# Earlier load of the next token block in the feed-forward stage, with a separate buffer for the deferred projection's residual rows

A Trainium2 kernel in Tile, reviewed for correctness before it was run.

## The reference

~~~python
import numpy as np
import jax
import jax.numpy as jnp
def _softmax(x, axis=-1):
    return jax.nn.softmax(x, axis=axis)
def _gelu(x):
    return jax.nn.gelu(x, approximate=True)
def _silu(x):
    return jax.nn.silu(x)
def _sigmoid(x):
    return jax.nn.sigmoid(x)
def _layernorm(x, axis=-1, eps=1e-05):
    m = jnp.mean(x, axis=axis, keepdims=True)
    v = jnp.var(x, axis=axis, keepdims=True)
    return (x - m) / jnp.sqrt(v + eps)
def _scatter_add(tgt, idx, src, axis=0):
    return tgt.at[idx].add(src)
def _segment_sum(src, seg, n):
    return jax.ops.segment_sum(src, seg, n)
kernel_name = 'mk_sandwich_d1_jaxref_r4_7a4c79'
def setup_inputs(seed: int=0):
    np.random.seed(seed)
    _w = jnp.asarray
    def _L0_attn_setup():
        import jax, jax.numpy as jnp
        import numpy as np
        B, N, D = (8, 256, 256)
        H = 16
        HD = D // H
        key = jax.random.key(seed)
        ks = jax.random.split(key, 5)
        s = 0.02
        return {'x': jax.random.normal(ks[0], (B, N, D), dtype=jnp.float32), 'w_attn': jax.random.normal(ks[1], (D, 3 * D), dtype=jnp.float32) * s, 'b_attn': jnp.zeros((3 * D,), dtype=jnp.float32), 'w_proj': jax.random.normal(ks[2], (D, D), dtype=jnp.float32) * s, 'b_proj': jnp.zeros((D,), dtype=jnp.float32)}
    _L0_attn_in = _L0_attn_setup()
    def _L0_ffn_setup():
        import jax, jax.numpy as jnp
        import numpy as np
        D_IN, D_HID = (256, 1024)
        def _ternary(key, shape):
            return jax.random.randint(key, shape, -1, 2).astype(jnp.float32)
        def _tlin(x, w, s):
            return jnp.einsum('bsi,oi->bso', x, w) * s
        key = jax.random.key(seed)
        ks = jax.random.split(key, 12)
        inv = lambda fan: 1.0 / np.sqrt(fan).astype(np.float32)
        return {'x': jax.random.normal(ks[0], (4, 512, D_IN), dtype=jnp.float32), 'w1_w': _ternary(ks[1], (D_HID, D_IN)), 'w1_s': jax.random.uniform(ks[2], (D_HID,), dtype=jnp.float32) * inv(D_IN), 'w2_w': _ternary(ks[3], (D_HID, D_IN)), 'w2_s': jax.random.uniform(ks[4], (D_HID,), dtype=jnp.float32) * inv(D_IN), 'h1_w': _ternary(ks[5], (D_HID, D_HID)), 'h1_s': jax.random.uniform(ks[6], (D_HID,), dtype=jnp.float32) * inv(D_HID), 'h2_w': _ternary(ks[7], (D_HID, D_HID)), 'h2_s': jax.random.uniform(ks[8], (D_HID,), dtype=jnp.float32) * inv(D_HID), 'w3_w': _ternary(ks[9], (D_IN, D_HID)), 'w3_s': jax.random.uniform(ks[10], (D_IN,), dtype=jnp.float32) * inv(D_HID)}
    _L0_ffn_in = _L0_ffn_setup()
    _d = {'L0_attn_x': _L0_attn_in['x'], 'L0_attn_w_attn': _L0_attn_in['w_attn'], 'L0_attn_b_attn': _L0_attn_in['b_attn'], 'L0_attn_w_proj': _L0_attn_in['w_proj'], 'L0_attn_b_proj': _L0_attn_in['b_proj'], 'L0_ffn_w1_w': _L0_ffn_in['w1_w'], 'L0_ffn_w1_s': _L0_ffn_in['w1_s'], 'L0_ffn_w2_w': _L0_ffn_in['w2_w'], 'L0_ffn_w2_s': _L0_ffn_in['w2_s'], 'L0_ffn_h1_w': _L0_ffn_in['h1_w'], 'L0_ffn_h1_s': _L0_ffn_in['h1_s'], 'L0_ffn_h2_w': _L0_ffn_in['h2_w'], 'L0_ffn_h2_s': _L0_ffn_in['h2_s'], 'L0_ffn_w3_w': _L0_ffn_in['w3_w'], 'L0_ffn_w3_s': _L0_ffn_in['w3_s']}
    _x0 = _d['L0_attn_x']
    _d['L0_attn_x'] = jax.random.normal(jax.random.fold_in(jax.random.key(seed), 1), (1, 4096, 256), dtype=_x0.dtype)
    del _x0
    return _d
def reference(L0_attn_x, L0_attn_w_attn, L0_attn_b_attn, L0_attn_w_proj, L0_attn_b_proj, L0_ffn_w1_w, L0_ffn_w1_s, L0_ffn_w2_w, L0_ffn_w2_s, L0_ffn_h1_w, L0_ffn_h1_s, L0_ffn_h2_w, L0_ffn_h2_s, L0_ffn_w3_w, L0_ffn_w3_s):
    def _L0_attn_ref(x, w_attn, b_attn, w_proj, b_proj):
        import jax, jax.numpy as jnp
        import numpy as np
        B, N, D = (8, 256, 256)
        H = 16
        HD = D // H
        b, n, d = x.shape
        hd = d // H
        scale = hd ** (-0.5)
        qkv = x @ w_attn + b_attn
        q, k, v = jnp.split(qkv, 3, axis=-1)
        q = q.reshape(b, n, H, hd).transpose(0, 2, 1, 3)
        k = k.reshape(b, n, H, hd).transpose(0, 2, 1, 3)
        v = v.reshape(b, n, H, hd).transpose(0, 2, 1, 3)
        logits = jnp.einsum('bhqd,bhkd->bhqk', q, k) * scale
        causal = jnp.tril(jnp.ones((n, n), dtype=bool))
        logits = jnp.where(causal[None, None, :, :], logits, -jnp.inf)
        weights = jax.nn.softmax(logits, axis=-1)
        out = jnp.einsum('bhqk,bhkd->bhqd', weights, v)
        out = out.transpose(0, 2, 1, 3).reshape(b, n, d)
        return out @ w_proj + b_proj
    def _L0_ffn_ref(x, w1_w, w1_s, w2_w, w2_s, h1_w, h1_s, h2_w, h2_s, w3_w, w3_s):
        import jax, jax.numpy as jnp
        import numpy as np
        D_IN, D_HID = (256, 1024)
        def _ternary(key, shape):
            return jax.random.randint(key, shape, -1, 2).astype(jnp.float32)
        def _tlin(x, w, s):
            return jnp.einsum('bsi,oi->bso', x, w) * s
        h = jax.nn.silu(_tlin(x, w1_w, w1_s)) * _tlin(x, w2_w, w2_s)
        h = jax.nn.gelu(_tlin(h, h1_w, h1_s), approximate=False)
        h = jax.nn.gelu(_tlin(h, h2_w, h2_s), approximate=False)
        return _tlin(h, w3_w, w3_s)
    x = L0_attn_x
    x = x + _layernorm(_L0_attn_ref(_layernorm(x, axis=-1), L0_attn_w_attn, L0_attn_b_attn, L0_attn_w_proj, L0_attn_b_proj), axis=-1)
    x = x + _layernorm(_L0_ffn_ref(_layernorm(x, axis=-1), L0_ffn_w1_w, L0_ffn_w1_s, L0_ffn_w2_w, L0_ffn_w2_s, L0_ffn_h1_w, L0_ffn_h1_s, L0_ffn_h2_w, L0_ffn_h2_s, L0_ffn_w3_w, L0_ffn_w3_s), axis=-1)
    return x
_drawn_inputs = setup_inputs
def setup_inputs(seed=0):
    import zlib
    import numpy as np
    out = dict(_drawn_inputs(seed))
    spreads = {'L0_attn_b_attn': (0.0, 0.1), 'L0_attn_b_proj': (0.0, 0.1)}
    factors = {}
    for name, (base, spread) in spreads.items():
        noise = np.random.default_rng([zlib.crc32(name.encode()), seed]).standard_normal(out[name].shape)
        drawn = base * np.exp(spread * noise) if base else spread * noise
        out[name] = jnp.asarray(drawn.astype(out[name].dtype))
    for name, factor in factors.items():
        out[name] = (out[name] * factor).astype(out[name].dtype)
    return out
~~~

## The kernel before

This version passed the check below.

Parts that the change does not touch are left out, as marked.

~~~python
from collections import deque
from contextlib import ExitStack
from itertools import chain, cycle
import concourse.bass as bass
import concourse.tile as tile
from concourse import mybir
from concourse._compat import with_exitstack
from concourse.masks import make_identity
F32 = mybir.dt.float32
F32R = mybir.dt.float32r
AF = mybir.ActivationFunctionType
ALU = mybir.AluOpType
AX = mybir.AxisListType
PSUM = bass.MemoryType.PSUM
P = 128
QB = 512
NT = QB // P
NEG = -1.0e30
EPS = 1e-5
LAG = 2
LEAD = 3
class Background:
    BESIDE = "beside"
    def __init__(self, beside=lambda: None):
        self.work = deque()
        self.beside = beside
    def piece(self, gen):
        done = next(gen, False)
        while done == self.BESIDE:
            self.beside()
            done = next(gen, False)
        return done
    def add(self, name, gen, size, first=False):
        self.work.insert(0 if first else len(self.work), [name, gen, size])
    def step(self):
        while self.work:
            head = self.work[0]
            head[2] = max(head[2] - 1, 0)
            if self.piece(head[1]) is not False:
                return
            self.work.popleft()
    def pace(self, left):
        for _ in range(-(-sum(size for *_, size in self.work) // left)):
            self.step()
    def finish(self, name=None):
        while self.work and (name is None or any(w[0] == name for w in self.work)):
            self.step()
@with_exitstack
# ... lines 49 to 67 left out
):
    nc = tc.nc
    S, D = x.shape
    F = w1.shape[1]
    H = 16
    HD = D // H
    HW = 32
    VW = HD + 1
    G = H // 4
    NB = S // QB
    DC = D // P
    FC = F // P
    SCALE = HD ** -0.5
    const = ctx.enter_context(tc.tile_pool(name="const", bufs=1))
    xpool = ctx.enter_context(tc.tile_pool(name="xpool", bufs=3))
    scratch = ctx.enter_context(
        tc.tile_pool(name="scratch", bufs=1, space=bass.MemoryType.DRAM)
    )
    stat = ctx.enter_context(tc.tile_pool(name="stat", bufs=3))
    def rows(src, j):
        return src[j * QB : (j + 1) * QB, :].rearrange("(t p) d -> p t d", p=P)
    def load_block(j, src=x):
        t = xpool.tile([P, NT, D], F32, tag="x", name=f"x{j}")
        nc.sync.dma_start(out=t, in_=rows(src, j))
        return t
    x1 = [
        scratch.tile([QB, D], F32, tag=f"x1_{j}", name=f"x1_{j}") for j in range(NB)
    ]
    xb = {j: load_block(j) for j in range(2)}
    flag = ctx.enter_context(tc.tile_pool(name="flag", bufs=1)).tile(
        [1, 1], mybir.dt.int32, tag="flag", name="flag"
    )
    sources = {"w1": w1, "w2": w2, "h1": h1, "h2": h2, "w3": w3}
    rounded = {
        key: scratch.tile(list(src.shape), F32, tag=f"r_{key}", name=f"r_{key}")
        for key, src in sources.items()
    }
    ident = const.tile([P, P], F32, tag="ident", name="ident")
    make_identity(nc, ident)
    neghalf = const.tile([P, NT], F32, tag="neghalf", name="neghalf")
    nc.gpsimd.memset(neghalf, -0.5)
    def layernorm_stats(src, mv, t):
        st = stat.tile([P, nc.vector.BN_STATS_DIM], F32, tag="bn", name="bn")
        nc.vector.bn_stats(st, src)
        nc.vector.bn_aggr(mv[:, t, :], st)
    def mean_of(src, mv, t):
        junk = const.tile([P, D], F32, tag="junk", name="junk")
# ... lines 115 to 117 left out
    def spread_of(src, mv, t):
        junk = const.tile([P, D], F32, tag="junk", name="junk")
# ... lines 120 to 122 left out
    def rstd_of(mv):
        ve = stat.tile([P, NT], F32, tag="ve", name="ve")
        nc.gpsimd.tensor_scalar(ve, mv[:, :, 1], 1.0 / D, EPS, ALU.mult, ALU.add)
        rstd = stat.tile([P, NT], F32, tag="rstd", name="rstd")
        nc.gpsimd.tensor_tensor(rstd, ve, neghalf, ALU.pow)
        return rstd
    def shift_and_scale(dst, src, mv, rstd, t, engine):
        engine.tensor_scalar(
            dst, src, mv[:, t, 0:1], rstd[:, t : t + 1], ALU.add, ALU.mult
        )
    def layernorm_rstd(mv):
        n = mv.shape[1]
        ve = stat.tile([P, n], F32, tag=f"ve{n}", name="ve")
        nc.vector.tensor_scalar_add(ve, mv[:, :, 1], EPS)
        rstd = stat.tile([P, n], F32, tag=f"rstd{n}", name="rstd")
# ... lines 138 to 143 left out
    pieces = ctx.enter_context(tc.tile_pool(name="pieces", bufs=1))
    def piece(tag, name, dtype=F32):
        return pieces.tile([P, QB], dtype, tag=tag, name=name)
    def weight_pieces(key, tags):
        return {
            (c, o): piece(tag, f"{key}_{c}_{o}", F32R) for (c, o), tag in tags.items()
        }
    spare = [f"{t}{i}" for t in ("wqk", "full", "hi", "lo") for i in range(2)]
    TAGS = {key: {(c, o): spare.pop(0) for c in range(DC) for o in range(2)} for key in ("w1", "w2")}
    for key, at in (("h1", 0), ("h2", FC)):
        TAGS[key] = {(c, o): f"k{at + c}_{o}" for o in range(2) for c in range(FC)}
    def load_pieces(src, tiles):
        for (c, o), t in tiles.items():
            nc.sync.dma_start(
                out=t.bitcast(F32), in_=src[c * P : (c + 1) * P, o * QB : (o + 1) * QB]
            )
    wp = const.tile([P, DC, D], F32, tag="wp", name="wp")
    bp = const.tile([P, D], F32, tag="bp", name="bp")
    weighed = [scratch.tile([G, P, QB], F32, tag=f"av_{j}", name=f"avd_{j}") for j in range(NB)]
    inverse = [scratch.tile([H, QB], F32, tag=f"inv_{j}", name=f"invd_{j}") for j in range(NB)]
    PREP, PROJECT, NORM = 26, 28, 12
    def project(j, room):
        last = j == NB - 1
        xj = load_block(j)
        sums = stat.tile([P, H * QB // P], F32, tag="sums", name=f"sums_{j}")
        heads = weighed[j].rearrange("g (h e) n -> (g h) e n", e=HW)
        nc.sync.dma_start(out=sums, in_=heads[:, HD, :].rearrange("h (a n) -> h a n", a=8))
        for _ in range(5 if 1 < j < NB - 1 else 3):
            yield True
        nc.vector.reciprocal(sums, sums)
        yield True
        nc.sync.dma_start(out=inverse[j].rearrange("h (a n) -> (h a) n", a=8), in_=sums)
        oT, inv = room.features(j)
        for c in range(DC):
            mine = slice(8 * c, 8 * (c + 1))
            nc.sync.dma_start(out=oT[:, c, :], in_=heads[mine, 0:HD, :])
            nc.sync.dma_start(
                out=inv[:, c, :],
                in_=inverse[j][mine, None, :].to_broadcast([8, HD, QB]),
            )
        for _ in range(4):
            yield True
        for c in range(DC):
            nc.gpsimd.tensor_tensor(oT[:, c, :], oT[:, c, :], inv[:, c, :], ALU.mult)
            yield True
        for _ in range(2):
            yield True
        y = room.tokens(j)
        mv = stat.tile([P, NT, 2], F32, tag="mv", name=f"mvy_{j}")
        for half in range(0, NT, 2):
            ps = room.bank(f"py_{j}_{half}").rearrange("p (t f) -> p t f", t=2)
            for t in range(2):
                for c in range(DC):
# ... lines 197 to 204 left out
            if last:
                nc.vector.tensor_tensor(
                    y[:, half : half + 2, :],
                    ps,
                    bp[:, None, :].to_broadcast([P, 2, D]),
                    ALU.add,
                )
                for t in range(half, half + 2):
                    layernorm_stats(y[:, t, :], mv, t)
            else:
                nc.scalar.copy(y[:, half : half + 2, :], ps)
                nc.gpsimd.tensor_tensor(
                    y[:, half : half + 2, :],
                    y[:, half : half + 2, :],
                    bp[:, None, :].to_broadcast([P, 2, D]),
                    ALU.add,
                )
            yield True
        if not last:
            for t in range(NT):
                mean_of(y[:, t, :], mv, t)
                yield True
                spread_of(y[:, t, :], mv, t)
                yield True
        rstd = (layernorm_rstd if last else rstd_of)(mv)
        for t in range(NT):
            (normalize if last else shift_and_scale)(
                y[:, t, :], y[:, t, :], mv, rstd, t, nc.gpsimd
            )
            nc.gpsimd.tensor_tensor(y[:, t, :], y[:, t, :], xj[:, t, :], ALU.add)
            yield True
        nc.sync.dma_start(out=rows(x1[j], 0), in_=y)
        yield True
    def norm_block(j, room, done):
        xj = xb[j] = load_block(0, x1[j])
        for _ in range(3):
            yield True
        mv = stat.tile([P, NT, 2], F32, tag="mv", name=f"mvf_{j}")
        for t in range(NT):
            layernorm_stats(xj[:, t, :], mv, t)
            yield True
        rstd = layernorm_rstd(mv)
        xh = room.tokens(j)
        for t in range(NT):
            normalize(xh[:, t, :], xj[:, t, :], mv, rstd, t)
        yield True
        pts = [room.bank(f"ptf_{j}_{c}") for c in range(DC)]
        for c in range(DC):
            for t in range(NT):
                nc.tensor.transpose(
                    pts[c][:, t * P : (t + 1) * P], xh[:, t, c * P : (c + 1) * P], ident
                )
        done(pts)
        yield True
    ALL_ENGINES = {
        mybir.EngineType.PE,
        mybir.EngineType.Pool,
        mybir.EngineType.DVE,
        mybir.EngineType.Activation,
        mybir.EngineType.SP,
    }
    def load_scale(pool, src, tag):
        s = pool.tile([P, FC], F32, tag=tag, name=tag)
        nc.gpsimd.dma_start(out=s, in_=src.rearrange("(c p) -> p c", p=P))
        return s
    s1 = load_scale(const, w1_s, "s1")
    s2 = load_scale(const, w2_s, "s2")
    sh1 = load_scale(const, h1_s, "sh1")
    sh2 = load_scale(const, h2_s, "sh2")
    xT0 = [
        const.tile([P, DC, QB], F32R, tag=f"xT0{p}", name=f"xT0{p}") for p in "hl"
    ]
    with ExitStack() as actx:
        aw = actx.enter_context(tc.tile_pool(name="aw", bufs=1))
        kv = actx.enter_context(tc.tile_pool(name="kv", bufs=1))
        wk2 = actx.enter_context(tc.tile_pool(name="wk2", bufs=2))
        wk1 = actx.enter_context(tc.tile_pool(name="wk1", bufs=1))
        qp = actx.enter_context(tc.tile_pool(name="qp", bufs=3))
        ep = actx.enter_context(tc.tile_pool(name="ep", bufs=5))
        ps_s = actx.enter_context(tc.tile_pool(name="ps_s", bufs=2, space=PSUM))
        ps_av = actx.enter_context(tc.tile_pool(name="ps_av", bufs=1, space=PSUM))
        ps_m = actx.enter_context(tc.tile_pool(name="ps_m", bufs=3, space=PSUM))
        def bank(name):
            return ps_m.tile([P, 512], F32, tag="m", name=name)
        def two_banks(name):
            return ps_s.tile([P, 2, QB], F32, tag="s", name=name)
        class Room:
            def bank(self, name):
                return two_banks(name)[:, 0, :]
            def features(self, j):
                return [wk1.tile([P, DC, QB], F32, tag=t, name=f"{t}o_{j}") for t in ("o", "T")]
            def tokens(self, j):
                return wk1.tile([P, NT, D], F32, tag="y", name=f"y_{j}")
        wqk = [piece(f"wqk{d}", f"wqk{d}") for d in range(DC)]
        for d in range(DC):
            nc.scalar.dma_start(out=wqk[d], in_=w_attn[d * P : (d + 1) * P, 0 : 2 * D])
        wv = aw.tile([P, DC, D], F32, tag="wv", name="wv")
        nc.scalar.dma_start(
            out=wv, in_=w_attn[:, 2 * D : 3 * D].rearrange("(c p) f -> p c f", p=P)
        )
        bv = aw.tile([P, DC], F32, tag="bv", name="bv")
        nc.scalar.dma_start(out=bv, in_=b_attn[2 * D : 3 * D].rearrange("(c p) -> p c", p=P))
        bqk = aw.tile([P, 2 * DC], F32, tag="bqk", name="bqk")
        nc.scalar.dma_start(out=bqk, in_=b_attn[0 : 2 * D].rearrange("(s p) -> p s", p=P))
        nc.vector.tensor_scalar(bqk[:, 0:DC], bqk[:, 0:DC], SCALE, None, ALU.mult)
        two = aw.tile([P, 2], F32, tag="two", name="two")
        nc.vector.tensor_reduce(
            two,
            ident.rearrange("p (i pr e) -> p pr i e", i=2, pr=2)[:, :, :, 0:2],
            AX.XY,
            ALU.add,
        )
        identr = aw.tile([P, P], F32R, tag="identr", name="identr")
        nc.vector.tensor_copy(identr, ident)
        ones = [aw.tile([P, P], F32R, tag=f"ones{pr}", name=f"ones{pr}") for pr in range(2)]
# ... lines 320 to 323 left out
        mask = aw.tile([P, QB], F32, tag="mask", name="mask")
# ... lines 325 to 335 left out
        halves_of = {
            (s, j): scratch.tile([H, 2, 2, HD, QB], F32, tag=f"{s}_{j}", name=f"{s}_{j}")
            for s in "kq"
            for j in range(NB)
        }
        def features(j, s, c, engine):
# ... lines 342 to 353 left out
            nc.scalar.activation(
# ... lines 355 to 357 left out
                bias=bqk[:, i * DC + c : i * DC + c + 1],
                scale=1.0 if i else SCALE,
            )
            hi = piece(f"hi{c % 2}", f"hi{s}_{j}_{c}")
# ... lines 362 to 364 left out
            for half, part in enumerate((hi, lo)):
                for d in range(2):
                    at = (d, half) if i else (half, d)
                    nc.sync.dma_start(
                        out=halves_of[s, j][8 * c : 8 * (c + 1), at[0], at[1]], in_=part
                    )
        def load_rows(tag, name, key, j, h):
            t = (piece if key == "k" else query)(tag, name, F32R)
            nc.sync.dma_start(
                out=t.bitcast(F32),
                in_=halves_of[key, j][h : h + 2].rearrange("h a b d n -> (h a b d) n"),
            )
            return t
        def query(tag, name, dtype):
            return qp.tile([P, QB], dtype, tag=tag, name=name)
        def queries(j, g):
            qT[j, g] = [
                load_rows(f"q{pr}", f"q{pr}_{j}_{g}", "q", j, 4 * g + 2 * pr) for pr in range(2)
            ]
        chunks = [(n, c) for n in range(G * NB) for c in range(n // G + 1)]
        RING = 2 * NB
        kT, asked = {}, [0]
# ... lines 387 to 402 left out
        def prep(j, engine=nc.gpsimd):
            xj = xb[j] if j in xb else load_block(j)
            for _ in range(3):
                yield True
            mv = stat.tile([P, NT, 2], F32, tag="mv", name=f"mv_{j}")
            ahead = j < 2
            for t in range(NT):
                if ahead:
                    layernorm_stats(xj[:, t, :], mv, t)
                else:
                    mean_of(xj[:, t, :], mv, t)
                    yield True
                    spread_of(xj[:, t, :], mv, t)
                yield True
            v_j = kv.tile([P, NT, H * VW + HD], F32, tag=f"v{j}", name=f"v{j}")
# ... lines 418 to 420 left out
            nc.gpsimd.memset(v_heads[:, :, :, HD:VW], 1.0)
            rstd = (layernorm_rstd if ahead else rstd_of)(mv)
            for t in range(NT):
                (normalize if ahead else shift_and_scale)(
                    xj[:, t, :], xj[:, t, :], mv, rstd, t, engine
                )
                yield True
            for _ in range(3):
                yield True
            xT = xTs[j] = wk1.tile([P, DC, QB], F32, tag="T", name=f"xT_{j}")
            ps = two_banks(f"pt_{j}")
            for c in range(DC):
                for t in range(NT):
                    nc.tensor.transpose(
                        ps[:, c, t * P : (t + 1) * P], xj[:, t, c * P : (c + 1) * P], ident
                    )
            nc.scalar.copy(xT, ps)
# ... lines 438 to 459 left out
        def maxima(j, g):
            mcol = mcols[g % 2]
            neg = stat.tile([P, NT, 4], F32, tag="neg", name=f"neg_{j}_{g}")
            for t in range(NT):
                mx = stat.tile([P, 4, NB], F32, tag="mx", name=f"mx_{j}_{g}_{t}")
                for c in range(j + 1):
                    n = QB if c < j else (t + 1) * P
                    yield [(j, g, t, c, pr, n, mx, neg, mcol) for pr in (1, 0)]
        class MaxUnit:
# ... lines 469 to 485 left out
            def finish(self):
                j, g, t, c, pr = self.at
                n = self.n
                for h, ps in self.ps.items():
                    if not self.diagonal:
                        nc.vector.tensor_reduce(
                            self.mx[:, h, c : c + 1], ps[:, 0:n], AX.X, ALU.max
                        )
                        continue
                    nc.vector.tensor_tensor_reduce(
# ... lines 496 to 499 left out
                        scalar=-3.0e38,
                        op0=ALU.add,
                        op1=ALU.max,
                        accum_out=self.mx[:, h, c : c + 1],
                    )
                if not (self.diagonal and pr == 0):
                    return False
                neg, mcol = self.neg, self.mcol
# ... lines 508 to 512 left out
                high = stat.tile([P, NT, 4], F32R, tag="high", name=f"high_{j}_{g}")
# ... lines 514 to 519 left out
            def to_rows(self):
# ... lines 521 to 530 left out
                mrow = wk2.tile([P, QB], F32R, tag="mrow", name=f"mrow_{j}_{g}")
                nc.vector.tensor_copy(mrow, ps)
                mT[j, g] = mrow
        class ScoreUnit:
            def __init__(self, j, g, kt, pr, alone=False):
# ... lines 536 to 538 left out
                self.diagonal = c == j
                self.q0 = tt * P if self.diagonal else 0
                name = f"s_{j}_{g}_{kt}_{pr}"
                if alone:
                    self.ps = [bank(f"{name}_{i}") for i in range(2)]
                else:
                    both = ps_s.tile([P, 2, QB], F32, tag="s", name=name)
                    self.ps = [both[:, i, :] for i in range(2)]
                self.sources = [p[:, None, :] for p in self.ps] if alone else [both]
            def products(self):
                j, g, kt, pr = self.at
# ... lines 550 to 559 left out
            def finish(self):
                j, g, kt, pr = self.at
                q0 = self.q0
                e = ep.tile([P, 2, QB], F32, tag="e", name=f"e_{j}_{g}_{kt}_{pr}")
# ... lines 564 to 580 left out
        class Values:
            def __init__(self):
                self.queue = deque()
                self.av = None
            def add(self, j, g, kt, q0, es, now):
                self.queue.append((now + LAG, j, g, kt, q0, es))
            def step(self, now):
                if not self.queue or self.queue[0][0] > now:
                    return
                _, j, g, kt, q0, es = self.queue.popleft()
                last = NT * (j + 1) - 1
                if self.av is None:
                    self.av = ps_av.tile([P, QB], F32, tag="av", name=f"av_{j}_{g}")
# ... lines 594 to 602 left out
                if kt == last:
                    av_sb = wk1.tile([P, QB], F32, tag="av_sb", name=f"av_sb_{j}_{g}")
                    nc.scalar.copy(av_sb, self.av)
                    self.av = None
                    nc.sync.dma_start(out=weighed[j][g], in_=av_sb)
                    if g == G - 1 and j < NB - 1:
                        bg.add(("project", j), project(j, room), PROJECT)
        mcols = [aw.tile([P, NT, P], F32R, tag=f"mcol{i}", name=f"mcol{i}") for i in range(2)]
        for mcol in mcols:
            nc.gpsimd.memset(mcol.bitcast(F32), 0.0)
        PW = 256
        fit = aw.tile([P, PW], F32, tag="fit", name="fit")
        nc.gpsimd.memset(fit, 1.0)
        def halve_weights():
# ... lines 617 to 621 left out
            ]
            loaded, done = deque(), deque()
            def load(key, at):
                w = wk2.tile([P, PW], F32, tag="wc", name="wc")
                nc.sync.dma_start(out=w, in_=sources[key][at])
                loaded.append(w)
            def store():
                key, at, hi = done.popleft()
                nc.sync.dma_start(out=rounded[key][at], in_=hi.bitcast(F32))
            load(*places[0])
            yield True
            for n, (key, at) in enumerate(places):
                if done:
                    store()
                if n + 1 < len(places):
                    load(*places[n + 1])
                w = loaded.popleft()
                hi = wk2.tile([P, PW], F32R, tag="wh", name="wh")
                nc.gpsimd.tensor_copy(hi, w)
                nc.gpsimd.tensor_tensor(w, w, hi, ALU.subtract)
                nc.gpsimd.tensor_scalar(w, w, 0.0, None, ALU.is_equal)
                nc.gpsimd.tensor_tensor(fit, fit, w, ALU.mult)
                done.append((key, at, hi))
                yield True
            store()
        def count_low():
            col = stat.tile([P, 1], F32, tag="col", name="col")
            nc.vector.tensor_reduce(col, fit, AX.X, ALU.add)
            ps = two_banks("pcol")[:, 0, :]
            nc.tensor.transpose(ps[0:1, 0:P], col, ident)
            total = stat.tile([1, 1], F32, tag="total", name="total")
            nc.vector.tensor_reduce(total, ps[0:1, 0:P], AX.X, ALU.add)
            nc.vector.tensor_scalar(flag, total, float(P * PW), None, ALU.is_lt)
        bg = Background(lambda: unit_beside())
        halving = halve_weights()
        actx.enter_context(tc.manual_schedule(engines=ALL_ENGINES))
        room = Room()
        def first_features(pts):
            for c in range(DC):
                hi, lo = (t[:, c, :] for t in xT0)
                nc.scalar.copy(hi, pts[c])
                nc.vector.tensor_tensor(lo, pts[c], hi, ALU.subtract)
        items = [(j, g) for j in range(NB) for g in range(G)]
        count = [NT * (j + 1) for j, g in items]
        first = [sum(count[:n]) for n in range(len(items) + 1)]
        stream = (pair for item in items for pair in maxima(*item))
        rows_due = deque()
        def issue(unit):
            unit.products()
            done = unit.finish()
            if done is True:
                rows_due.append((now + 4, unit))
            return done
        def rows_of(limit):
            while rows_due and rows_due[0][0] <= limit:
                rows_due.popleft()[1].to_rows()
        ahead, begun_pair, item = [], [], (0, 0)
        def unit_beside():
            j, g = item
            if not begun_pair and 1 <= j < NB - 1 and g < G - 1 and len(ahead) < NT:
                begun_pair.extend(next(stream))
                ahead.append(1)
# ... lines 684 to 686 left out
        W = {}
# ... lines 688 to 690 left out
        for c in range(DC):
# ... lines 692 to 697 left out
            )
        nc.vector.tensor_tensor(bp, bp, ps, ALU.add)
        for j in range(2):
            work = prep(j, (nc.vector, nc.gpsimd)[j])
            while bg.piece(work) is not False:
                pass
            if j == 0:
# ... lines 705 to 712 left out
        for n, (j, g) in enumerate(items):
            if n + 2 < len(items):
                queries(*items[n + 2])
            if g == G - 1 and j + 2 < NB:
                bg.finish(("prep", j + 2))
            if (j, g) == (NB - 2, 0):
                for key in ("w1", "w2"):
                    W[key] = weight_pieces(key, TAGS[key])
                    load_pieces(rounded[key], W[key])
            if (j, g) == (NB - 1, G - 2):
                for _ in halving:
                    pass
                bg.add(("norm", 0), norm_block(0, room, first_features), NORM)
            if (j, g) == (NB - 1, G - 1):
                W["h1"] = weight_pieces("h1", TAGS["h1"])
                load_pieces(rounded["h1"], W["h1"])
# ... lines 729 to 734 left out
            for kt in range(count[n]):
                ask(n, kt)
                if (g, kt) == (0, 2) and j + 2 < NB:
                    bg.add(("prep", j + 2), prep(j + 2), PREP)
                due = begun + (goal - begun) * (kt + 1) // count[n] - issued
                pairs = [next(stream) for _ in range(due)]
# ... lines 741 to 744 left out
                es = [
                    issue(ScoreUnit(j, g, kt, pr, not pairs and next(alone)))
                    for pr in range(2)
                ]
# ... lines 749 to 754 left out
                now += 2
                values.add(j, g, kt, max(kt - NT * j, 0) * P, es, now - 1)
                rows_of(now)
                bg.pace(count[n] - kt + count[n] * max(G - 2 - g, 0))
                if j > 0 and kt % 4 == 2 and kt < NT * j:
                    next(halving, None)
            rows_of(now + 2)
            if n == len(items) - 2:
                count_low()
        while values.queue:
            values.step(now)
            now += 1
        bg.finish()
    def feed_forward(halves):
        parts = 2 if halves else 1
        with ExitStack() as fctx:
            fw = fctx.enter_context(tc.tile_pool(name="fw", bufs=1))
            f1 = fctx.enter_context(tc.tile_pool(name="f1", bufs=1))
            f2 = fctx.enter_context(tc.tile_pool(name="f2", bufs=2))
            hp = fctx.enter_context(tc.tile_pool(name="hp", bufs=2 if halves else 3))
            ps_f = fctx.enter_context(tc.tile_pool(name="ps_f", bufs=6, space=PSUM))
            ps_t = fctx.enter_context(tc.tile_pool(name="ps_t", bufs=2, space=PSUM))
            fctx.enter_context(tc.manual_schedule(engines=ALL_ENGINES))
            def single(ap):
                return ap.bitcast(F32R) if halves else ap
            class Room:
                def bank(self, name):
                    return ps_t.tile([P, QB], F32, tag="t", name=f"{name}_{parts}")
                def features(self, j):
                    return [
                        t for i in range(parts, 3) for t in activations(DC, f"oi{i}_{parts}")
                    ]
                def tokens(self, j):
                    return f1.tile([P, NT, D], F32, tag="y", name=f"yn_{j}_{parts}")
            s3 = fw.tile([P, D], F32, tag="s3", name=f"s3_{parts}")
            nc.gpsimd.dma_start(out=s3, in_=w3_s.partition_broadcast(P))
            w3_r = fw.tile([P, FC, D], F32R, tag="w3", name=f"w3_{parts}")
            w3_sb = w3_r.bitcast(F32)
            room, bg = Room(), Background()
            if halves:
                tiles = {**W, "h2": weight_pieces("h2", TAGS["h2"])}
                load_pieces(rounded["h2"], tiles["h2"])
            nc.sync.dma_start(
                out=w3_sb, in_=(rounded if halves else sources)["w3"].rearrange("(c p) f -> p c f", p=P)
            )
            def weights(key, oc, kc):
                if halves:
                    at = slice(oc % 4 * P, (oc % 4 + 1) * P)
                    return [tiles[key][c, oc // 4][:, at] for c in range(kc)]
                w = f2.tile([P, FC, P], F32, tag="raw", name=f"{key}_{oc}")
                src = sources[key][:, oc * P : (oc + 1) * P]
                nc.sync.dma_start(out=w[:, 0:kc, :], in_=src.rearrange("(c p) f -> p c f", p=P))
                return [w[:, c, :] for c in range(kc)]
            def activations(n, name):
                return [
                    (f1 if halves and n == DC else hp).tile(
                        [P, n, QB], F32, tag=f"h{n}{p}", name=f"{name}{p}"
                    )
                    for p in "hl"[:parts]
                ]
            def settle(dst, c, full):
# ... lines 816 to 819 left out
            def chunk(dst, c, name):
                if not halves:
                    return dst[0][:, c, :]
                return f2.tile([P, QB], F32, tag="full", name=name)
            xTs = {}
            def keep_features(j):
                def done(pts):
                    xT = xTs[j] = activations(DC, f"xTf{parts}_{j}")
                    for c in range(DC):
                        nc.scalar.copy(single(xT[0][:, c, :]), pts[c])
                        if halves:
# ... lines 831 to 835 left out
                            )
                return done
            def linear(key, ocs, src, kc, name, late=0):
                banks = [ps_f.tile([P, QB], F32, tag="f", name=f"{name}_{oc}") for oc in ocs]
                ws = [weights(key, oc, kc) for oc in ocs]
                for cs in filter(len, (range(kc - late), range(kc - late, kc))):
                    for ps, w in zip(banks, ws):
                        for c in cs:
                            for i, part in enumerate(src):
                                nc.tensor.matmul(
# ... lines 846 to 848 left out
                                    start=(c == 0 and i == 0),
                                    stop=(c == kc - 1 and i == parts - 1),
                                )
                        if cs.stop == kc:
                            yield ps
            xTs[0] = [t.bitcast(F32) for t in xT0]
            if not halves:
                xTs[0] = activations(DC, "xTf0")
                nc.vector.tensor_tensor(xTs[0][0], *xT0, ALU.add)
            due = []
            def leave(j, y, mv, ts, rstd):
                for i, t in enumerate(range(ts.start, ts.stop)):
                    nc.vector.tensor_scalar(
                        y[:, t, :], y[:, t, :], mv[:, t, 0:1], rstd[:, i : i + 1],
                        ALU.subtract, ALU.mult,
                    )
                    (nc.vector if (j, t) == (NB - 1, NT - 1) else nc.gpsimd).tensor_tensor(
                        y[:, t, :], y[:, t, :], xb[j][:, t, :], ALU.add
                    )
                nc.sync.dma_start(
                    out=out[j * QB + ts.start * P : j * QB + ts.stop * P, :].rearrange(
                        "(t p) d -> p t d", p=P
                    ),
                    in_=y[:, ts, :],
                )
            for j in range(NB):
                xT = xTs[j]
                ha = activations(FC, f"ha{parts}_{j}")
                if j == 1:
                    bg.add("project", project(NB - 1, room), PROJECT)
                for oc in range(FC):
                    za, = linear("w1", [oc], xT, DC, f"za{parts}_{j}")
                    zb, = linear("w2", [oc], xT, DC, f"zb{parts}_{j}")
                    sl = f2.tile([P, QB], F32, tag="sl", name=f"sl{parts}_{j}_{oc}")
                    nc.scalar.activation(sl, za, AF.Silu, scale=s1[:, oc : oc + 1])
                    h = chunk(ha, oc, f"fa{parts}_{j}_{oc}")
                    nc.vector.scalar_tensor_tensor(
                        h, zb, s2[:, oc : oc + 1], sl, ALU.mult, ALU.mult
                    )
                    settle(ha, oc, h)
                    bg.step()
                if j + 1 < NB:
                    bg.add("norm", norm_block(j + 1, room, keep_features(j + 1)), NORM)
                src = ha
                for layer, (key, sc) in enumerate((("h1", sh1), ("h2", sh2))):
                    hb = activations(FC, f"hb{parts}_{j}_{layer}")
                    ahead = 3 if halves and layer == 0 else 1
                    name = f"z{parts}_{j}_{layer}"
                    for oc, z in enumerate(
                        chain(
                            linear(key, range(ahead), src, FC, name, 3 if ahead > 1 else 0),
                            *(linear(key, [oc], src, FC, name) for oc in range(ahead, FC)),
                        )
                    ):
                        h = chunk(hb, oc, f"fb{parts}_{j}_{layer}_{oc}")
                        nc.scalar.activation(h, z, AF.Gelu, scale=sc[:, oc : oc + 1])
                        settle(hb, oc, h)
                        for _ in range(1 + 2 * (j == 1)):
                            bg.step()
                    src = hb
                bg.finish()
                y = f1.tile([P, NT, D], F32, tag="yf", name=f"yf{parts}_{j}")
                mv = stat.tile([P, NT, 2], F32, tag="mv", name=f"mvo{parts}_{j}")
                def outputs(ts, late=0):
                    banks = {t: ps_f.tile([P, QB], F32, tag="f", name=f"pyf{parts}_{j}_{t}") for t in ts}
                    for cs in filter(len, (range(FC - late), range(FC - late, FC))):
                        for t, ps in banks.items():
                            for c in cs:
                                for i, part in enumerate(src):
                                    nc.tensor.matmul(
                                        ps[:, 0:D],
                                        lhsT=single(part[:, c, t * P : (t + 1) * P]),
                                        rhs=(w3_r if halves else w3_sb)[:, c, :],
                                        start=(c == 0 and i == 0),
                                        stop=(c == FC - 1 and i == parts - 1),
                                    )
                            if cs.stop == FC:
                                yield t, ps
                for t, ps in chain(outputs(range(2), 2), *(outputs([t]) for t in range(2, NT))):
                    nc.vector.tensor_tensor(y[:, t, :], ps[:, 0:D], s3, ALU.mult)
                    layernorm_stats(y[:, t, :], mv, t)
                    if j == NB - 1:
                        one = slice(t, t + 1)
                        due.append((j, y, mv, one, layernorm_rstd(mv[:, one, :])))
                        while len(due) > (t < NT - 1):
                            leave(*due.pop(0))
                if j < NB - 1:
                    leave(j, y, mv, slice(0, NT), layernorm_rstd(mv))
    low = nc.values_load(flag, min_val=0, max_val=1)
# ... lines 938 to 941 left out
def kernel(**inputs):
# ... lines 943 to 960 left out
    args = [
        nc.dram_tensor(k, v.shape, mybir.dt.from_np(v.dtype), kind="ExternalInput").ap()
        for k, v in arrays.items()
    ]
    args.append(nc.dram_tensor("out_0_dram", x.shape[-2:], F32, kind="ExternalOutput").ap())
# ... lines 966 to 970 left out
~~~

## The change

The feed-forward loop should fetch the attention output of block j+1 at the start of block j, so that the layer norm feeding the next block never waits for its load. `norm_block` takes the loaded tile as `early`, skips its waiting steps, and gains one step between the normalisation and the transposes. To keep the three `x` slots for the prefetch, the last block's projection takes its residual rows from a room-specific `block`, which in the feed-forward stage borrows the idle `yf` slot. Block 1 needs fewer background steps per output chunk, so its rate drops from three to two.

~~~diff
--- before.py
+++ after.py
@@ -163,9 +163,10 @@
     inverse = [scratch.tile([H, QB], F32, tag=f"inv_{j}", name=f"invd_{j}") for j in range(NB)]
     PREP, PROJECT, NORM = 26, 28, 12
     def project(j, room):
         last = j == NB - 1
-        xj = load_block(j)
+        xj = room.block(j)
+        nc.sync.dma_start(out=xj, in_=rows(x, j))
         sums = stat.tile([P, H * QB // P], F32, tag="sums", name=f"sums_{j}")
         heads = weighed[j].rearrange("g (h e) n -> (g h) e n", e=HW)
         nc.sync.dma_start(out=sums, in_=heads[:, HD, :].rearrange("h (a n) -> h a n", a=8))
         for _ in range(5 if 1 < j < NB - 1 else 3):
@@ -234,12 +235,16 @@
             nc.gpsimd.tensor_tensor(y[:, t, :], y[:, t, :], xj[:, t, :], ALU.add)
             yield True
         nc.sync.dma_start(out=rows(x1[j], 0), in_=y)
         yield True
-    def norm_block(j, room, done):
-        xj = xb[j] = load_block(0, x1[j])
-        for _ in range(3):
-            yield True
+    def norm_block(j, room, done, early=None):
+        if early is None:
+            xb[j] = load_block(0, x1[j])
+            for _ in range(3):
+                yield True
+        else:
+            xb[j] = early
+        xj = xb[j]
         mv = stat.tile([P, NT, 2], F32, tag="mv", name=f"mvf_{j}")
         for t in range(NT):
             layernorm_stats(xj[:, t, :], mv, t)
             yield True
@@ -247,8 +252,10 @@
         xh = room.tokens(j)
         for t in range(NT):
             normalize(xh[:, t, :], xj[:, t, :], mv, rstd, t)
         yield True
+        if early is not None:
+            yield True
         pts = [room.bank(f"ptf_{j}_{c}") for c in range(DC)]
         for c in range(DC):
             for t in range(NT):
                 nc.tensor.transpose(
@@ -290,8 +297,10 @@
             return ps_s.tile([P, 2, QB], F32, tag="s", name=name)
         class Room:
             def bank(self, name):
                 return two_banks(name)[:, 0, :]
+            def block(self, j):
+                return xpool.tile([P, NT, D], F32, tag="x", name=f"x{j}")
             def features(self, j):
                 return [wk1.tile([P, DC, QB], F32, tag=t, name=f"{t}o_{j}") for t in ("o", "T")]
             def tokens(self, j):
                 return wk1.tile([P, NT, D], F32, tag="y", name=f"y_{j}")
@@ -779,8 +788,10 @@
                 return ap.bitcast(F32R) if halves else ap
             class Room:
                 def bank(self, name):
                     return ps_t.tile([P, QB], F32, tag="t", name=f"{name}_{parts}")
+                def block(self, j):
+                    return f1.tile([P, NT, D], F32, tag="yf", name=f"x{j}_{parts}")
                 def features(self, j):
                     return [
                         t for i in range(parts, 3) for t in activations(DC, f"oi{i}_{parts}")
                     ]
@@ -873,8 +884,10 @@
                 )
             for j in range(NB):
                 xT = xTs[j]
                 ha = activations(FC, f"ha{parts}_{j}")
+                if j + 1 < NB:
+                    early = load_block(0, x1[j + 1])
                 if j == 1:
                     bg.add("project", project(NB - 1, room), PROJECT)
                 for oc in range(FC):
                     za, = linear("w1", [oc], xT, DC, f"za{parts}_{j}")
@@ -887,9 +900,10 @@
                     )
                     settle(ha, oc, h)
                     bg.step()
                 if j + 1 < NB:
-                    bg.add("norm", norm_block(j + 1, room, keep_features(j + 1)), NORM)
+                    norm = norm_block(j + 1, room, keep_features(j + 1), early)
+                    bg.add("norm", norm, NORM)
                 src = ha
                 for layer, (key, sc) in enumerate((("h1", sh1), ("h2", sh2))):
                     hb = activations(FC, f"hb{parts}_{j}_{layer}")
                     ahead = 3 if halves and layer == 0 else 1
@@ -902,9 +916,9 @@
                     ):
                         h = chunk(hb, oc, f"fb{parts}_{j}_{layer}_{oc}")
                         nc.scalar.activation(h, z, AF.Gelu, scale=sc[:, oc : oc + 1])
                         settle(hb, oc, h)
-                        for _ in range(1 + 2 * (j == 1)):
+                        for _ in range(1 + (j == 1)):
                             bg.step()
                     src = hb
                 bg.finish()
                 y = f1.tile([P, NT, D], F32, tag="yf", name=f"yf{parts}_{j}")
~~~

## The check

The check is the build for the chip, then a run in the instruction-level simulator with its race detector on. The run must end, and the outputs must be finite and agree with the reference within bounds. The ways it can end:

A. it passes
B. a data race: two accesses to the same memory (SBUF, PSUM or DRAM) that nothing orders, a PSUM bank conflict among them
C. a semaphore race: a wait that different increments can meet, or an increment or clear that is not ordered with a wait and can change what the wait sees
D. deadlock or hang: instructions wait on each other for ever, whether the build finds the cycle, the simulator stops, or the run times out
E. NaN or inf turns up in an output or on the way
F. wrong values: finite, but they differ from the reference by more than the check allows
G. a read of memory that was never written or still holds another tile's data, or an access out of bounds
H. the build refuses the kernel: no space, an operand or instruction that the hardware rules do not allow, or a check of the builder such as low-precision accumulation
I. the chip stops the program with an error

## The review, before the run

**Slots of `xpool` tag `x` (3 buffers).** This is the riskiest count, because each block now holds two tiles from its start. At block j the live tiles are `xb[j]`, read until `leave(j)`, and `early`, which becomes `xb[j+1]`.

`feed_forward` has two variants (`halves` true or false) chosen at run time by `flag`, and both read the attention stage's `xb[0]`. The worst case is that its slot stays held through the first variant. Then j=0 needs 2 slots and j=1 needs `xb[0]`, `xb[1]`, `xb[2]`, which is exactly 3. At j=2, `xb[3]` reuses the slot of `xb[1]`, whose last readers are the additions in `leave(1)`, traced before the new `load_block`. The same holds up to j=6. Had `project` kept its `x` tile, j=1 would need a fourth; `room.block` removes it.

**Cycles through the in-order SP queue.** `early` may hold SP until `leave(j-1)` has added the residual. That work uses DVE and GpSimd on matmuls already issued, and its output DMA precedes `early` on SP. Without halves, the `raw` weights of block j queue behind `early`, but nothing `early` waits for needs them.

**Slot `yf` in `f1` (1 buffer).** The order is `yf_0`, then the projection's `x7`, then `yf_1`.
- `x7` is first written by `nc.sync.dma_start(out=xj, in_=rows(x, j))` at block 1's first background step, after `leave(0)` has issued the DMA that reads `yf_0`. The skill's DMA page says two DMAs on one queue are not ordered without a completion wait. The slot release supplies that wait.
- The last readers of `x7` are the four additions `y[:, t, :], y[:, t, :], xj[:, t, :]`. They are traced by the time `bg.finish()` returns, which is before `y = f1.tile(... tag="yf" ...)`.
- Both shapes are `[P, NT, D]` F32, so the slot and SBUF use do not grow.

**Background counts in block 1.** For the last block, `project` yields 3+1+4+2+2+2+4+1 = 19 times. `norm_block` with `early` yields 4+1+1+1 = 7. The available steps are 8 in the w1/w2 loop plus 2×16 in h1/h2, or 40, against 26 plus generator endings. Any remainder is drained by `bg.finish()`. Other blocks have 16 steps for 7.

**Features of the projection with halves.** `oT` and `inv` share `h2h`/`h2l` (1 buffer) with `xT` of block 1. Their loads are traced at step 5 (oc=4) and wait for matmuls up to oc=7. Those matmuls use resident weights, and the GpSimd multiplies come at step 9, after the loop. The change leaves the rate of these first eight steps alone. Without halves, tag `h2h` has three slots for `xT`, `oT` and `inv`.

**DRAM `x1`.** Blocks 1 to 6 are written during attention. Block 7 is written by `project` in block 1, completed by `bg.finish()`, and prefetched only at j=6. No prefetch is traced before its producer, so the DRAM tile dependency orders them.

**Python binding.** `early` is passed as an argument when the generator is made, so later loop trips cannot alter it. `xb[j] = early` runs by the end of the previous block, before `leave(j)` or `mean`/variance use. `norm_block(0, room, first_features)` in attention keeps the old path. The attention `Room.block` with the explicit DMA equals the old `load_block(j)`.

**PSUM and stat tiles.** The projection precedes the norm in the same queue, so `ps_t`, `mv`, `bn` and `rstd4` keep their order. The extra yield comes before the banks are taken and holds no new bank.

**Numerics.** The same operations run on the same data, so no rounding changes.

**Least trusted place.** This is the `x` slot count in the first variant at j=1, where all three slots can be in use. It closes at exactly three.

A 0.92, B 0.01, C 0.005, D 0.03, E 0.005, F 0.01, G 0.01, H 0.008, I 0.002

Forecast: A

## The result

The version passed the check. It also gave the right result on a Trainium2 chip.

## An earlier try

An earlier version of this change deadlocked:

~~~text
DeadlockException: Deadlock detected!
Tile x7_22008 (needed by I-22009, InstDMACopy from kernel.py::91) is waiting for a slot of tag 'x' of pool 'xpool' (bufs=3); all of that tag's slots are held by x0_19678, x0_21381, x0_21990.
Tile sl2_1_6_22110 (needed by I-22111, InstActivation from kernel.py::891) is waiting for a slot of tag 'sl' of pool 'f2' (bufs=2); all of that tag's slots are held by sl2_1_4_22071, sl2_1_5_22094.
Tile z2_1_0_0_22134 (needed by I-22137, InstMatmult from kernel.py::851) is waiting for a slot of tag 'f' of pool 'ps_f' (bufs=6); all of that tag's slots are held by za2_1_6_22100, za2_1_7_22116, zb2_1_4_22066, zb2_1_5_22089, zb2_1_6_22105, zb2_1_7_22121.
If the tiles on a line above must be live at the same time, raise bufs= for their tag or give some of them another tag.
  line 975, in kernel: with tile.TileContext(nc) as tc:
~~~

From that version to this one:

~~~diff
--- before.py
+++ after.py
@@ -158,19 +158,20 @@
                 out=t.bitcast(F32), in_=src[c * P : (c + 1) * P, o * QB : (o + 1) * QB]
             )
     wp = const.tile([P, DC, D], F32, tag="wp", name="wp")
     bp = const.tile([P, D], F32, tag="bp", name="bp")
     weighed = [scratch.tile([G, P, QB], F32, tag=f"av_{j}", name=f"avd_{j}") for j in range(NB)]
     inverse = [scratch.tile([H, QB], F32, tag=f"inv_{j}", name=f"invd_{j}") for j in range(NB)]
     PREP, PROJECT, NORM = 26, 28, 12
     def project(j, room):
         last = j == NB - 1
-        xj = load_block(j)
+        xj = room.block(j)
+        nc.sync.dma_start(out=xj, in_=rows(x, j))
         sums = stat.tile([P, H * QB // P], F32, tag="sums", name=f"sums_{j}")
         heads = weighed[j].rearrange("g (h e) n -> (g h) e n", e=HW)
         nc.sync.dma_start(out=sums, in_=heads[:, HD, :].rearrange("h (a n) -> h a n", a=8))
         for _ in range(5 if 1 < j < NB - 1 else 3):
             yield True
         nc.vector.reciprocal(sums, sums)
         yield True
         nc.sync.dma_start(out=inverse[j].rearrange("h (a n) -> (h a) n", a=8), in_=sums)
         oT, inv = room.features(j)
@@ -291,18 +292,20 @@
         ps_av = actx.enter_context(tc.tile_pool(name="ps_av", bufs=1, space=PSUM))
         ps_m = actx.enter_context(tc.tile_pool(name="ps_m", bufs=3, space=PSUM))
         def bank(name):
             return ps_m.tile([P, 512], F32, tag="m", name=name)
         def two_banks(name):
             return ps_s.tile([P, 2, QB], F32, tag="s", name=name)
         class Room:
             def bank(self, name):
                 return two_banks(name)[:, 0, :]
+            def block(self, j):
+                return xpool.tile([P, NT, D], F32, tag="x", name=f"x{j}")
             def features(self, j):
                 return [wk1.tile([P, DC, QB], F32, tag=t, name=f"{t}o_{j}") for t in ("o", "T")]
             def tokens(self, j):
                 return wk1.tile([P, NT, D], F32, tag="y", name=f"y_{j}")
         wqk = [piece(f"wqk{d}", f"wqk{d}") for d in range(DC)]
         for d in range(DC):
             nc.scalar.dma_start(out=wqk[d], in_=w_attn[d * P : (d + 1) * P, 0 : 2 * D])
         wv = aw.tile([P, DC, D], F32, tag="wv", name="wv")
         nc.scalar.dma_start(
@@ -780,18 +783,20 @@
             hp = fctx.enter_context(tc.tile_pool(name="hp", bufs=2 if halves else 3))
             ps_f = fctx.enter_context(tc.tile_pool(name="ps_f", bufs=6, space=PSUM))
             ps_t = fctx.enter_context(tc.tile_pool(name="ps_t", bufs=2, space=PSUM))
             fctx.enter_context(tc.manual_schedule(engines=ALL_ENGINES))
             def single(ap):
                 return ap.bitcast(F32R) if halves else ap
             class Room:
                 def bank(self, name):
                     return ps_t.tile([P, QB], F32, tag="t", name=f"{name}_{parts}")
+                def block(self, j):
+                    return f1.tile([P, NT, D], F32, tag="yf", name=f"x{j}_{parts}")
                 def features(self, j):
                     return [
                         t for i in range(parts, 3) for t in activations(DC, f"oi{i}_{parts}")
                     ]
                 def tokens(self, j):
                     return f1.tile([P, NT, D], F32, tag="y", name=f"yn_{j}_{parts}")
             s3 = fw.tile([P, D], F32, tag="s3", name=f"s3_{parts}")
             nc.gpsimd.dma_start(out=s3, in_=w3_s.partition_broadcast(P))
             w3_r = fw.tile([P, FC, D], F32R, tag="w3", name=f"w3_{parts}")
@@ -891,34 +896,34 @@
                     nc.scalar.activation(sl, za, AF.Silu, scale=s1[:, oc : oc + 1])
                     h = chunk(ha, oc, f"fa{parts}_{j}_{oc}")
                     nc.vector.scalar_tensor_tensor(
                         h, zb, s2[:, oc : oc + 1], sl, ALU.mult, ALU.mult
                     )
                     settle(ha, oc, h)
                     bg.step()
                 if j + 1 < NB:
                     norm = norm_block(j + 1, room, keep_features(j + 1), early)
-                    bg.add("norm", norm, NORM, first=True)
+                    bg.add("norm", norm, NORM)
                 src = ha
                 for layer, (key, sc) in enumerate((("h1", sh1), ("h2", sh2))):
                     hb = activations(FC, f"hb{parts}_{j}_{layer}")
                     ahead = 3 if halves and layer == 0 else 1
                     name = f"z{parts}_{j}_{layer}"
                     for oc, z in enumerate(
                         chain(
                             linear(key, range(ahead), src, FC, name, 3 if ahead > 1 else 0),
                             *(linear(key, [oc], src, FC, name) for oc in range(ahead, FC)),
                         )
                     ):
                         h = chunk(hb, oc, f"fb{parts}_{j}_{layer}_{oc}")
                         nc.scalar.activation(h, z, AF.Gelu, scale=sc[:, oc : oc + 1])
                         settle(hb, oc, h)
-                        for _ in range(1 + 2 * (j == 1)):
+                        for _ in range(1 + (j == 1)):
                             bg.step()
                     src = hb
                 bg.finish()
                 y = f1.tile([P, NT, D], F32, tag="yf", name=f"yf{parts}_{j}")
                 mv = stat.tile([P, NT, 2], F32, tag="mv", name=f"mvo{parts}_{j}")
                 def outputs(ts, late=0):
                     banks = {t: ps_f.tile([P, QB], F32, tag="f", name=f"pyf{parts}_{j}_{t}") for t in ts}
                     for cs in filter(len, (range(FC - late), range(FC - late, FC))):
                         for t, ps in banks.items():
~~~

## Which parts matter

Each of these was run through the same check:

- the change without its part at lines 167 to 167 (from `xj = load_block(j)`) of the kernel before: deadlocked ("DeadlockException: Deadlock detected! / Tile x7_22008 (needed by I-22009, InstDMACopy from kernel.py::91) is waiting for a slot of tag 'x' of pool 'xpool' (bufs=3); all of that tag's slots are held by x0_19678, x0_21381, x0_21990. / Tile sl2_1_6_22110 (needed by I-22111, InstActivation from kernel.py::895) is waiting for a slot of tag 'sl' of pool 'f2' (bufs=2); all of that tag's slots are held by sl2_1_4_22071, sl2_1_5_22094.")

## Why

**Tag `x` of `xpool`, three buffers.** This is where the change could fail, and the runs decide it. `early = load_block(0, x1[j + 1])` makes the next block's tile live from the start of block j. At block 1 that gives the tile of block 0 from attention, the tile of block 1 loaded during block 0, and the new tile for block 2.

All three are named `x0`, since `load_block(0, ...)` names its tile after its first argument. The tool listed three `x0` tiles as holders and `x7` as the waiter, as this count predicts. The part-removed run keeps every other part but has `xj = load_block(j)` in `project`, and it deadlocks. So the line that decides is `xj = room.block(j)` with the `yf` tag behind it in the feed-forward `Room`. The slower rate `1 + (j == 1)` and the plain `bg.add("norm", norm, NORM)` did not save that run.

**Why the fourth tile could not wait.** In code order the three holders are first written before `x7`. Two of them are released only after it: block 1's tile is read by `leave` at the end of block 1, and block 2's tile a block later. Block 0's tile has its reads in `leave` of block 0 behind it, yet it was still held. A read in the other feed-forward variant, which uses the same `xb[0]`, would explain that. The order of the variants is in lines left out.

In `project`, the load of `sums` follows the load of `x7` on the sync queue. `nc.vector.reciprocal(sums, sums)` runs at the fourth background step, after chunk oc=3. VectorE then cannot reach the multiply of oc=4. The earlier try's message shows this: `sl2_1_6` waits while `sl2_1_4` and `sl2_1_5` are held, and `zb2_1_4` to `zb2_1_7` fill four banks. `leave` of block 1 is further down the same queues, so the slot can never come back.

**The borrowed `yf` slot.** For its slot, `x7` now waits only on `yf` of block 0, whose output DMA was issued by `leave` before block 1 began. That wait points backward. Its last readers are the additions with `xj[:, t, :]`, all traced before `y = f1.tile(... tag="yf" ...)`: by the printed yields they come at background steps 15 to 18, inside the `h1` loop, and `bg.finish()` stands in front as well. Writing `y` before those additions are traced would turn the wait forward (not run). Both tiles have shape `[P, NT, D]` in F32, so the pool does not grow.

**Later blocks.** From block 2 on, `early` takes a slot freed by `leave` of an earlier block (the previous one where `xb[0]` stays held), which is traced first.

**Features of the projection.** With halves, `oT` and `inv` share tags with block 1's `xT`. Their loads come at step 5 and wait for the oc=7 matmuls. Those matmuls use resident weights, and the GpSimd multiplies come at step 9, after the loop. The norm of block 2 runs behind the projection in the background queue.

**DRAM `x1`.** Blocks 1 to 6 are written in attention. Block 7 is written in block 1, before `bg.finish()` there returns, then read at block 6.

**Not settled.** The earlier try also put the norm first in the queue. Both failing runs kept `load_block(j)` in `project`, so whether that ordering would fail by itself was not run. The removal of the three waiting yields, the extra yield and the rate of two were not tested separately either.

## On a chip

The check is one simulator run, while the Trainium skill's "DMA: Bandwidth & Descriptors" says DMAs on one queue are not ordered without a completion wait; the reuse of `yf` between an output DMA and the load of `x7` rests on the wait from the slot release. The version also gave the right result on a Trainium2 chip, but nothing shown says how many runs that covers.

## The review in hindsight

The deciding step was right: "j=1 needs `xb[0]`, `xb[1]`, `xb[2]`, which is exactly 3", followed by "Had `project` kept its `x` tile, j=1 would need a fourth; `room.block` removes it." The run without that part deadlocked with those counts. Taking `xb[0]` as held through the first variant was the careful assumption, and the three `x0` holders fit it.

The `yf` check was also sound, since it placed `leave(0)` before the load and `bg.finish()` before the next `yf` tile. One small flaw: the step budget counts "plus generator endings", but `step` pops a finished generator and goes on to the next in the same call, so an ending takes no step of its own while work remains.

## What to carry to other kernels

When a load is moved earlier, count the live tiles of its tag at every trip, including side work that draws from the same tag and tiles a later branch still reads. A tile over the count deadlocks when, for every holder, the work that would release it stands behind the waiter, through queue order or data. Before lending it an idle slot of the same shape, check that the slot's previous readers are traced before the borrower's first write, and the borrower's last readers before the slot's next writer. Here one such borrowed slot separated a pass from a deadlock.
